# A change to a kernel

A Trainium2 kernel in raw Bass. Each change is traced through the code before it is run; then its result is given, and at the end why.

## The inputs

The reference program's inputs, by name, type and shape:

~~~text
L0_attn_x: float32 [4, 1024, 128]
L0_attn_wq: float32 [1, 128, 128]
L0_attn_wk: float32 [1, 128, 128]
L0_attn_wv: float32 [1, 128, 128]
L0_attn_wo: float32 [1, 128, 128]
L0_ffn_gate_weight: float32 [8, 128]
L0_ffn_W1: float32 [8, 128, 512]
L0_ffn_b1: float32 [8, 512]
L0_ffn_W2: float32 [8, 512, 128]
L0_ffn_b2: float32 [8, 128]
L0_ffn_Ws1: float32 [128, 512]
L0_ffn_bs1: float32 [512]
L0_ffn_Ws2: float32 [512, 128]
L0_ffn_bs2: float32 [128]
~~~

## The kernel

This version passes the check below. Parts that the changes do not touch are left out, as marked.

~~~python
from contextlib import ExitStack
import concourse.bass as bass
from concourse import mybir
ALU = mybir.AluOpType
ACT = mybir.ActivationFunctionType
AX = mybir.AxisListType
F32 = mybir.dt.float32
F32R = mybir.dt.float32r
BF16 = mybir.dt.bfloat16
I32 = mybir.dt.int32
P = 128
EPS = 1e-5
# ... lines 13 to 17 left out
RSQRT_MAGIC = 0x5F3759DF
def moe_layer(nc, x_in, wq_in, wk_in, wv_in, wo_in, gate_in, W1_in, b1_in, W2_in, b2_in,
              Ws1_in, bs1_in, Ws2_in, bs2_in, cos_in, sin_in, out):
    B, T, D = x_in.shape
    E, _, F = W1_in.shape
    assert D == P and F % P == 0 and T % 512 == 0
    TB = T // P
    NT = B * TB
    S = B * T
    NF = F // P
    K_TOP = 2 * S
    CH = 512
    NC = S // CH
    NE = E + 1
# ... lines 32 to 39 stand in the diff
    with ExitStack() as ctx:
        def sb(name, shape, dt):
            return ctx.enter_context(nc.sbuf_tensor(name, shape, dt))
        def pb(name, shape, dt):
            return ctx.enter_context(nc.psum_tensor(name, shape, dt))
        def sem(name):
            return ctx.enter_context(nc.semaphore(name))
        ident = sb("ident", [P, P], F32)
        ident_b = sb("ident_b", [P, P], BF16)
        mask_b = sb("mask_b", [P, P], BF16)
        before_b = sb("before_b", [P, P], BF16)
        ones_b = sb("ones_b", [P, P], BF16)
        pick_b = sb("pick_b", [P, E, P], BF16)
        costab = sb("costab", [P, T], F32)
        sintab = sb("sintab", [P, T], F32)
        w4 = sb("w4", [P, 4, D], F32)
        wvo = sb("wvo", [P, 3, D], F32)
        wp = sb("wp", [P, D], F32)
        rows = sb("rows", [NROWS, P], F32)
        cols = sb("cols", [P, NROWS], F32)
        gw_hi = sb("gw_hi", [P, P], F32R)
# ... lines 61 to 80 stand in the diff
        ra = sb("ra", [P, E, NT], F32)
        rb = sb("rb", [P, E, NT], F32)
        pow2 = sb("pow2", [P, E, NT], I32)
        rs = sb("rs", [P, 2, NT], F32)
        bit = sb("bit", [P, 32], I32)
        found = sb("found", [P, 1], I32)
        cand = sb("cand", [P, 1], I32)
        flag = sb("flag", [P, 1], I32)
        count_b = sb("count_b", [P, 1], BF16)
        count_f = sb("count_f", [P, 2], F32)
        eq_b = sb("eq_b", [P, E * NT], BF16)
        zeros = sb("zeros", [P, E * NT], F32)
        g_parts = sb("g_parts", [P, NT, 3, E], BF16)
        gT = sb("gT", [P, S], BF16)
        lgT = sb("lgT", [P, T], F32)
        w_raw = sb("w_raw", [P, 2, 2 * F], F32)
        w_hi = sb("w_hi", [P, 2, 2 * F], F32R)
        w_lo = sb("w_lo", [P, 2, 2 * F], F32R)
        h = [prob[:].rearrange("p a (f c) -> p (a f) c", c=CH), probT[:].rearrange("p a (f t) c -> p (a f) (t c)", f=2)]
        h_hi = sb("h_hi", [P, 2, NF, CH], F32R)
# ... lines 101 to 108 stand in the diff
        hbank = [big[f // 2][:, (f % 2) * 512:(f % 2) * 512 + 512] for f in range(NF)]
        s_w = sem("attention_weights_loaded")
        s_x = sem("x_loaded")
# ... lines 112 to 120 stand in the diff
        s_max = sem("row_max_ready")
        s_prob = sem("probs_ready")
        s_turn = sem("probs_turned")
        s_probT = sem("turned_probs_copied")
        s_att = sem("attention_tile_summed")
        s_x2 = sem("attention_added")
        s_hi2 = sem("normed2_hi_ready")
        s_lo2 = sem("normed2_lo_ready")
        s_lg = sem("logits_copied")
        s_lgT = sem("logits_turned")
        s_lgc = sem("logits_by_token_ready")
        s_gw = sem("gate_weight_ready")
        s_raw = sem("expert_weights_loaded")
        s_whi = sem("expert_weights_hi_ready")
# ... lines 135 to 141 left out
        s_gbank = sem("gate_rows_spread")
        s_gbc = sem("gate_rows_copied")
        s_gated = sem("expert_step_gated")
        s_acc = sem("expert_step_added")
        s_cnt = sem("count_ready")
        s_tot = sem("count_summed")
        s_gp = sem("gate_parts_ready")
        s_gt = sem("gate_parts_turned")
        s_gTc = sem("gate_parts_copied")
        s_fin = sem("result_turned")
        s_res = sem("result_added")
        s_out = sem("result_stored")
        s_dve = sem("vector_chain")
        s_pool0 = sem("pool_chain")
# ... lines 156 to 168 stand in the diff
            def w1_of(e):
                return W1_in[bass.ds(e, 1), :, :].rearrange("a d f -> d (a f)")
            def w2_of(e):
                return W2_in[bass.ds(e, 1), :, :].rearrange("a (c p) d -> p (a c) d", p=P)
            load_expert(0, Ws1_in, Ws2_in.rearrange("(c p) d -> p c d", p=P))
            sp.wait_ge(s_raw, 32)
            load_expert(1, w1_of(0), w2_of(0))
            with nc.sync.Fori(0, E // 2 - 1) as ep:
                for par in range(2):
                    sp.wait_ge(s_wlo, ep * 2 + (par + 2))
                    load_expert(par, w1_of(ep * 2 + (par + 1)), w2_of(ep * 2 + (par + 1)))
            sp.wait_ge(s_wlo, E)
            load_expert(0, w1_of(E - 1), w2_of(E - 1))
            for b in range(B):
                sp.wait_ge(s_res, b + 1)
                sp.dma_start(out[b, :, :].rearrange("(t p) d -> p t d", p=P),
                             x2[:, b * TB:(b + 1) * TB, :]).then_inc(s_out, 16)
            sp.wait_ge(s_out, 16 * B)
        @block.gpsimd
        def _(pool):
            g = nc.gpsimd
            n = [0]
            def then(ins):
                n[0] += 1
                ins.then_inc(s_pool0, 1)
                pool.wait_ge(s_pool0, n[0])
            then(g.memset(ident[:], 0.0))
            then(g.affine_select(out=ident[:], in_=ident[:], compare_op=ALU.not_equal, fill=1.0, base=0,
                                 pattern=[[-1, P]], channel_multiplier=1))
            g.tensor_copy(ident_b[:], ident[:]).then_inc(s_const, 1)
            then(g.memset(mask_b[:], 0.0))
            g.affine_select(out=mask_b[:], in_=mask_b[:], compare_op=ALU.is_ge, fill=MASKED, base=0,
                            pattern=[[-1, P]], channel_multiplier=1).then_inc(s_const, 1)
            g.memset(ones_b[:], 1.0).then_inc(s_const, 1)
            then(g.memset(before_b[:], 0.0))
            g.affine_select(out=before_b[:], in_=before_b[:], compare_op=ALU.is_ge, fill=1.0, base=0,
                            pattern=[[-1, P]], channel_multiplier=1).then_inc(s_const, 1)
            then(g.memset(pick_b[:], 0.0))
            for part in range(3):
                then(g.affine_select(out=pick_b[:], in_=pick_b[:], compare_op=ALU.not_equal, fill=1.0,
                                     base=-part * E, pattern=[[-1, E], [0, P]], channel_multiplier=1))
            g.memset(gw_hi[:].bitcast(F32), 0.0).then_inc(s_const, 1)
            g.memset(gw_lo[:].bitcast(F32), 0.0).then_inc(s_const, 1)
# ... lines 212 to 223 stand in the diff
                                ALU.subtract).then_inc(s_wlo, 1)
            def accumulate(done, c, par):
                pool.wait_ge(s_gated, done + 1)
                o = outT[:, bass.ds(c * CH, CH)]
                g.tensor_tensor(o, o, gated[:, par, :], ALU.add).then_inc(s_acc, 1)
            split_weights(0, 1)
            split_weights(1, 2)
            pool.wait_ge(s_acc, 2)
            with nc.gpsimd.Fori(0, NC // 2) as cp:
                for j in range(2):
                    accumulate(cp * 2 + j, cp * 2 + j, j)
            def expert(e, par, split):
                for j in range(2):
                    accumulate(e * NC + j, j, j)
                if split:
                    split_weights(1 - par, e + 2)
                with nc.gpsimd.Fori(1, NC // 2) as cp:
                    for j in range(2):
                        accumulate(e * NC + (cp * 2 + j), cp * 2 + j, j)
            with nc.gpsimd.Fori(0, E // 2 - 1) as ep:
                expert(ep * 2 + 1, 1, True)
                expert(ep * 2 + 2, 0, True)
            expert(E - 1, 1, True)
            expert(E, 0, False)
        @block.scalar
        def _(act):
            a = nc.scalar
            H = D // 2
            for j, w in ((0, wq_in), (2, wk_in)):
                w = w.rearrange("h m d -> m (h d)")
                act.dma_start(w4[:, j, :], w).then_inc(s_w, 16)
                act.dma_start(w4[:, j + 1, 0:H], w[:, H:D]).then_inc(s_w, 16)
                act.dma_start(w4[:, j + 1, H:D], w[:, 0:H]).then_inc(s_w, 16)
# ... lines 257 to 262 left out
            act.dma_start(rows[ROWS_GW:NROWS, :], gate_in).then_inc(s_w, 16)
            act.dma_start(costab[:], cos_in).then_inc(s_w, 16)
            act.dma_start(sintab[:], sin_in).then_inc(s_w, 16)
            act.wait_ge(s_w, 15 * 16)
            a.mul(w4[:, 0:2, :], w4[:, 0:2, :], QK_SCALE).then_inc(s_act0, 1)
            act.wait_ge(s_pe0, 1)
            a.copy(wvo[:, 1, :], turn[0][:, 0:P]).then_inc(s_act0, 1)
            act.wait_ge(s_pe0, 2)
            a.copy(cols[:], turn[1][:, 0:NROWS]).then_inc(s_act0, 1)
            act.wait_ge(s_act0, 3)
            act.wait_ge(s_const, 6)
            a.copy(gw_hi[:, 0:E], cols[:, ROWS_GW:NROWS]).then_inc(s_act0, 1)
            act.wait_ge(s_pe0, 3)
            a.copy(wp[:], turn[0][:, 0:P]).then_inc(s_act0, 1)
# ... lines 277 to 307 stand in the diff
                for f in range(NF):
                    act.wait_ge(s_h, s * NF + (f + 1))
                    if after:
                        act.wait_ge(s_hilo, s * 2 + (f // 2 - 3))
                    a.activation(h[par][:, f, :], hbank[f], ACT.Gelu_apprx_tanh,
                                 bias=bias[:, f:f + 1]).then_inc(s_gelu, 1)
                if gates:
                    act.wait_ge(s_gbank, s + (1 - NC))
                    act.wait_ge(s_gated, s - 1)
                    a.copy(gate_bc[:, par, :], summ[0][:]).then_inc(s_gbc, 1)
            position(0, 0, cols[:, 0:NF], False, after=False)
            position(1, 1, cols[:, 0:NF], False, after=False)
            with nc.scalar.Fori(1, NC // 2) as cp:
                for j in range(2):
                    position(cp * 2 + j, j, cols[:, 0:NF], False)
            def expert(e, par, split):
                bias = bias_now[:, par, :]
                a.copy(bias, cols[:, bass.ds(e * NF, NF)]).then_inc(s_bias, 1)
                act.wait_ge(s_bias, e)
                position(e * NC, 0, bias, True)
                position(e * NC + 1, 1, bias, True)
# ... lines 329 to 331 left out
                with nc.scalar.Fori(1, NC // 2) as cp:
                    for j in range(2):
                        position(e * NC + (cp * 2 + j), j, bias, True)
            with nc.scalar.Fori(0, E // 2 - 1) as ep:
                expert(ep * 2 + 1, 1, True)
                expert(ep * 2 + 2, 0, True)
            expert(E - 1, 1, True)
            expert(E, 0, False)
        @block.tensor
        def _(pe):
            t = nc.tensor
            pe.wait_ge(s_const, 9)
            pe.wait_ge(s_w, 15 * 16)
            t.transpose(turn[0][:, 0:P], wvo[:, 0, :], ident[:]).then_inc(s_pe0, 1)
            t.transpose(turn[1][:, 0:NROWS], rows[:], ident[0:NROWS, 0:NROWS]).then_inc(s_pe0, 1)
# ... lines 347 to 424 stand in the diff
                return m
            def hidden(c, s, w, f, first=False):
                if not first:
                    pe.wait_ge(s_gelu, s * NF + (f + 1 - NF))
                at = bass.ds(c * CH, CH)
                split_products(hbank[f], w, f * P, (xT_hi[:, at], xT_lo[:, at]), True, True).then_inc(s_h, 1)
            def output(s, w, par, f):
                if f % 2 == 0:
                    pe.wait_ge(s_hilo, s * 2 + (f // 2 + 1))
                m = split_products(turn[par][:], w, F + f * P, (h_hi[:, par, f, :], h_lo[:, par, f, :]),
                                   f == 0, f == NF - 1)
                if f == NF - 1:
                    m.then_inc(s_y, 1)
            pe.wait_ge(s_wlo, 1)
            for f in range(NF):
                hidden(0, 0, 0, f, first=True)
            def count(n):
                pe.wait_ge(s_cnt, n)
                t.matmul(summ[1][:, 0:1], ones_b[:], count_b[:], start=True, stop=True).then_inc(s_tot, 1)
            with nc.tensor.Fori(0, NBIT // 10) as r:
# ... lines 445 to 465 left out
            t.matmul(summ[0][:, 0:E * NT], before_b[:], eq_b[:], start=True, stop=True)
            t.matmul(summ[0][:, E * NT:2 * E * NT], ones_b[:], eq_b[:], start=True, stop=True).then_inc(s_tot, 1)
            pe.wait_ge(s_gp, 1)
            for n in range(4):
                if n >= 2:
                    pe.wait_ge(s_gTc, n - 1)
                for i in range(NT // 4):
                    m = t.transpose(summ[n % 2][0:3 * E, :].bitcast(BF16)[:, i * P:(i + 1) * P],
                                    g_parts[:, n * (NT // 4) + i, :, :].rearrange("p a e -> p (a e)"), ident_b[:])
                m.then_inc(s_gt, 1)
            def position(e, c, s, w, par, w_before):
# ... lines 477 to 479 left out
                t.matmul(summ[0][:], pick_b[:, bass.ds(e - 1, 1), :].rearrange("p a m -> p (a m)"),
                         gT[:, bass.ds(c * CH, CH)], start=True, stop=True).then_inc(s_gbank, 1)
                for f in range(NF):
                    output(s - 1, w_before, 1 - par, f)
            def expert(e, w):
# ... lines 485 to 487 left out
                with nc.tensor.Fori(1, NC // 2) as cp:
                    for j in range(2):
                        position(e, cp * 2 + j, e * NC + (cp * 2 + j), w, j, w)
            with nc.tensor.Fori(0, E // 2) as ep:
# ... lines 492 to 495 left out
            for b in range(B):
                if b == 0:
                    pe.wait_ge(s_gelu, NE * NC * NF)
                pe.wait_ge(s_acc, 2 + NC * E + 2 * (b + 1))
                if b >= 2:
                    pe.wait_ge(s_res, b - 1)
                for i in range(TB):
                    m = t.transpose(big[b % 2][:, i * P:(i + 1) * P],
                                    outT[:, (b * TB + i) * P:(b * TB + i + 1) * P], ident[:])
                m.then_inc(s_fin, 1)
        @block.vector
        def _(dve):
            vec = nc.vector
            class Chain:
                def __init__(self, base):
                    self.base, self.n = base, 0
                def then(self, ins):
                    self.n += 1
                    ins.then_inc(s_dve, 1)
                    dve.wait_ge(s_dve, self.base + self.n)
            start = Chain(0)
            for n in range(NBIT):
                m = vec.memset(bit[:, n:n + 1], 1 << (NBIT - 1 - n))
            start.then(m)
            start.then(vec.memset(found[:], 0))
            dve.wait_ge(s_act0, 4)
            vec.tensor_tensor(gw_lo[:, 0:E], cols[:, ROWS_GW:NROWS], gw_hi[:, 0:E].bitcast(F32),
# ... lines 523 to 592 stand in the diff
                vec.tensor_copy(h_hi[:, par, fs, :], h[par][:, fs, :]).then_inc(s_hp, 1)
            def lo_part(s, par, half):
                dve.wait_ge(s_hp, s * 2 + (half + 1))
                fs = slice(2 * half, 2 * half + 2)
                vec.tensor_tensor(h_lo[:, par, fs, :], h[par][:, fs, :], h_hi[:, par, fs, :].bitcast(F32),
                                  ALU.subtract).then_inc(s_hilo, 1)
            def gate(s, e, par, slot):
                dve.wait_ge(s_y, s + 1)
                dve.wait_ge(s_acc, s + 1)
                vec.scalar_tensor_tensor(gated[:, par, :], turn[par][:], cols[:, bass.ds(ROWS_B2 + e, 1)],
                                         gate_bc[:, slot, :], ALU.add, ALU.mult).then_inc(s_gated, 1)
            chain = Chain(base)
            hi_part(0, 0, 0)
# ... lines 606 to 608 left out
            dve.wait_ge(s_lgc, B)
            by_token = "p e t -> p t e"
            def spread(v_):
                return v_.unsqueeze(1).to_broadcast([P, E, NT])
            chain.then(vec.tensor_reduce(rs[:, 0, :], lg[:].rearrange(by_token), AX.X, ALU.max))
            chain.then(vec.tensor_tensor(ra[:], lg[:], spread(rs[:, 0, :]), ALU.subtract))
            chain.then(vec.tensor_scalar(ra[:], ra[:], -100.0, None, ALU.max))
            chain.then(vec.tensor_scalar(rb[:], ra[:], LOG2E, ROUND, ALU.mult, ALU.add))
            chain.then(vec.tensor_scalar(rb[:], rb[:], ROUND, -127.0, ALU.subtract, ALU.max))
            chain.then(vec.tensor_scalar(pow2[:], rb[:], 127.0, 8388608.0, ALU.add, ALU.mult))
            chain.then(vec.scalar_tensor_tensor(ra[:], rb[:], -LN2_HI, ra[:], ALU.mult, ALU.add))
            chain.then(vec.scalar_tensor_tensor(ra[:], rb[:], -LN2_LO, ra[:], ALU.mult, ALU.add))
            fact = [1.0, 1.0, 2.0, 6.0, 24.0, 120.0, 720.0, 5040.0]
            chain.then(vec.tensor_scalar(rb[:], ra[:], 1.0 / fact[7], None, ALU.mult))
            for d in range(6, 0, -1):
                chain.then(vec.scalar_tensor_tensor(rb[:], rb[:], 1.0 / fact[d], ra[:], ALU.add, ALU.mult))
            chain.then(vec.scalar_tensor_tensor(rb[:], rb[:], 1.0, pow2[:].bitcast(F32), ALU.add, ALU.mult))
            chain.then(vec.tensor_reduce(rs[:, 0, :], rb[:].rearrange(by_token), AX.X, ALU.add))
            chain.then(vec.reciprocal(rs[:, 1, :], rs[:, 0, :]))
            chain.then(vec.tensor_tensor(lg[:], rb[:], spread(rs[:, 1, :]), ALU.mult))
            flat = "p e t -> p (e t)"
            scores, ra_ = lg[:].rearrange(flat), ra[:].rearrange(flat)
            def bit_try(n, chain):
                b_n = bit[:, bass.ds(n, 1)]
                chain.then(vec.tensor_tensor(cand[:], found[:], b_n, ALU.bitwise_or))
                vec.tensor_scalar(ra_, scores, cand[:].bitcast(F32), None, ALU.is_ge, ALU.add,
                                  accum_out=count_b[:]).then_inc(s_cnt, 1)
            def bit_keep(n, chain):
                dve.wait_ge(s_tot, n + 1)
                chain.then(vec.tensor_scalar(flag[:], summ[1][:, 0:1], float(K_TOP), bit[:, bass.ds(n, 1)],
                                             ALU.is_ge, ALU.mult))
                chain.then(vec.tensor_tensor(found[:], found[:], flag[:], ALU.bitwise_or))
            base += chain.n
            with nc.vector.Fori(0, NBIT // 10) as r:
                chain = Chain(r * 30 + base)
                for j in range(2):
                    s, par = r * 2 + (1 + j), (1 + j) % 2
                    for n, work in enumerate((hi_part, lo_part, hi_part, lo_part, None)):
# ... lines 647 to 652 left out
                assert chain.n == 30
            chain = Chain(base + 3 * NBIT)
            limit = found[:].bitcast(F32)
            vec.tensor_scalar(ra_, scores, limit, None, ALU.is_gt, ALU.add, accum_out=count_b[:]).then_inc(s_cnt, 1)
            vec.tensor_scalar(eq_b[:], scores, limit, None, ALU.is_equal).then_inc(s_cnt, 1)
# ... lines 658 to 662 left out
            before, inside = summ[0][:, 0:E * NT], summ[0][:, E * NT:2 * E * NT]
            chain.then(vec.tensor_tensor_scan(ra_, inside, zeros[:], 0.0, ALU.add, ALU.add))
            chain.then(vec.tensor_tensor(ra_, ra_, inside, ALU.subtract))
            chain.then(vec.tensor_tensor(ra_, ra_, before, ALU.add))
            chain.then(vec.tensor_copy(count_f[:, 0:1], summ[1][:, 0:1]))
            chain.then(vec.tensor_scalar(ra_, ra_, count_f[:, 0:1], float(K_TOP), ALU.add, ALU.is_lt))
            chain.then(vec.tensor_tensor(ra_, ra_, eq_b[:], ALU.mult))
            chain.then(vec.scalar_tensor_tensor(ra_, scores, limit, ra_, ALU.is_gt, ALU.add))
            chain.then(vec.tensor_tensor(ra_, ra_, scores, ALU.mult))
            part = [g_parts[:, :, n, :].rearrange("p t e -> p e t") for n in range(3)]
            chain.then(vec.tensor_copy(part[0], ra[:]))
            chain.then(vec.tensor_tensor(rb[:], ra[:], part[0], ALU.subtract))
            chain.then(vec.tensor_copy(part[1], rb[:]))
            chain.then(vec.tensor_tensor(ra[:], rb[:], part[1], ALU.subtract))
            vec.tensor_copy(part[2], ra[:]).then_inc(s_gp, 1)
            for n in range(4):
                dve.wait_ge(s_gt, n + 1)
                m = vec.tensor_copy(gT[0:3 * E, n * (S // 4):(n + 1) * (S // 4)],
                                    summ[n % 2][0:3 * E, :].bitcast(BF16))
# ... lines 682 to 684 left out
            def position(e, s, par, first):
# ... lines 686 to 688 left out
                if not first:
# ... lines 690 to 694 left out
            def expert(e):
                position(e, e * NC, 0, True)
                position(e, e * NC + 1, 1, False)
                with nc.vector.Fori(1, NC // 2) as cp:
                    for j in range(2):
                        position(e, e * NC + (cp * 2 + j), j, False)
            with nc.vector.Fori(0, E // 2) as ep:
# ... lines 702 to 704 left out
            gate(NE * NC - 1, E, 1, 1)
            for b in range(B):
                dve.wait_ge(s_fin, b + 1)
                o = x2[:, b * TB:(b + 1) * TB, :].rearrange("p t d -> p (t d)")
                vec.tensor_tensor(o, o, big[b % 2][:], ALU.add).then_inc(s_res, 1)
def rotation_tables(T, D, base=10000.0):
    import numpy as np
    half = D // 2
    freqs = np.power(np.float32(base), -np.arange(half, dtype=np.float32) / np.float32(half)).astype(np.float32)
    angles = (freqs[:, None] * np.arange(T, dtype=np.float32)[None, :]).astype(np.float32)
# ... lines 715 to 718 left out
def kernel(**inputs):
# ... lines 720 to 724 left out
    B, T, D = arrays['L0_attn_x'].shape
    arrays['cos'], arrays['sin'] = rotation_tables(T, D)
    args = [nc.dram_tensor(name, a.shape, mybir.dt.from_np(a.dtype), kind="ExternalInput").ap()
            for name, a in arrays.items()]
    args.append(nc.dram_tensor("out", (B, T, D), F32, kind="ExternalOutput").ap())
# ... lines 730 to 732 left out
~~~

## The check

Each version is built for the chip and then run in the instruction-level simulator with its race detector on. The run must end, and the outputs must be finite and agree with the reference within bounds. A version can fail by a data race, a semaphore race, a deadlock, NaN or inf, wrong values, a read of memory that it has not written, or a refusal by the build. The simulator fills memory that was never written with NaN and refuses most reads of bytes that still belong to an earlier tile.

## Change 1, to the kernel above

~~~diff
--- before.py
+++ after.py
@@ -32,8 +32,7 @@
     QK_SCALE = 1.0 / D
     NBIT = 30
     assert NC == 8 and E % 2 == 0 and TB == 8 and NBIT == 5 * (NC - 2)
-    RING = TB + 8
-    R_XN, R_Q, R_QS, R_K, R_KS, R_V, R_S, R_XN2, R_LG = 0, 1, 2, 3, 4, 5, 6, 6 + TB, 7 + TB
+    ORDER = [TB - 1 - n // 2 if n % 2 == 0 else n // 2 for n in range(TB)]
     TURNS = sum((i + 4) // 4 for i in range(TB))
     ROWS_B1, ROWS_B2, ROWS_GW = 0, NE * NF, NE * NF + NE
     NROWS = ROWS_GW + E
@@ -61,20 +60,24 @@
         gw_lo = sb("gw_lo", [P, P], F32R)
         x2 = sb("x2", [P, NT, D], F32)
         xn = sb("xn", [P, TB, D], F32)
+        xn2 = sb("xn2", [P, TB, D], F32)
         xnT = sb("xnT", [P, T], F32)
         q = sb("q", [P, T], F32)
         k = sb("k", [P, T], F32)
-        qk_sin = sb("qk_sin", [P, T], F32)
         v = sb("v", [P, TB, D], F32)
         prob = sb("prob", [P, 2, T], F32)
         probT = sb("probT", [P, 2, TB, P], F32)
         neg_max = sb("neg_max", [P, TB], F32)
         row_sum = sb("row_sum", [P, TB], F32)
         row_inv = sb("row_inv", [P, TB], F32)
-        stats = sb("stats", [P, TB, 6], F32)
-        mv = sb("mv", [P, TB, 2], F32)
-        nw = sb("nw", [P, 4, TB], F32)
-        nwi = sb("nwi", [P, TB], I32)
+        stats = sb("stats", [P, NT, 6], F32)
+        mv = sb("mv", [P, NT, 2], F32)
+        stats2 = sb("stats2", [P, TB, 6], F32)
+        mv2 = sb("mv2", [P, TB, 2], F32)
+        inv1 = sb("inv1", [P, NT], F32)
+        inv2 = sb("inv2", [P, TB], F32)
+        nw = sb("nw", [P, 3, NT], F32)
+        nwi = sb("nwi", [P, NT], I32)
         xT_hi = sb("xT_hi", [P, S], F32R)
         xT_lo = sb("xT_lo", [P, S], F32R)
         lg = sb("lg", [P, E, NT], F32)
@@ -101,8 +104,10 @@
         h_lo = sb("h_lo", [P, 2, NF, CH], F32R)
         bias_now = sb("bias_now", [P, 2, NF], F32)
         gate_bc = sb("gate_bc", [P, 2, CH], F32)
+        nothing_v = sb("nothing_v", [P, 1], F32)
         gated = sb("gated", [P, 2, CH], F32)
         outT = sb("outT", [P, S], F32)
+        q_cos, q_sin, k_cos, k_sin = (outT[:, n * T:(n + 1) * T] for n in range(4))
         big = [pb(f"big{i}", [P, 1024], F32) for i in range(2)]
         turn = [pb(f"turn{i}", [P, 512], F32) for i in range(2)]
         summ = [pb(f"summ{i}", [P, 512], F32) for i in range(2)]
@@ -112,9 +117,16 @@
         s_const = sem("constants_ready")
         s_pe0 = sem("setup_products_done")
         s_act0 = sem("setup_copies_done")
-        s_xn = sem("normed_ready")
-        s_big = sem("scores_slot_filled")
-        s_xnT = sem("normed_turned")
+        s_xr = sem("x_of_later_batches_loaded")
+        s_xn = sem("normed1_ready")
+        s_xn2 = sem("normed2_ready")
+        s_xnp = sem("normed1_turned")
+        s_xnT = sem("normed1_turned_copied")
+        s_xn2p = sem("normed2_turned")
+        s_proj = sem("projection_summed")
+        s_vp = sem("values_summed")
+        s_lgp = sem("logits_summed")
+        s_s = sem("scores_summed")
         s_rot = sem("rotation_part_ready")
         s_qk = sem("query_or_key_ready")
         s_v = sem("values_ready")
@@ -156,13 +168,9 @@
         block = ctx.enter_context(nc.Block())
         @block.sync
         def _(sp):
-            def load_batch(b):
-                sp.dma_start(x2[:, bass.ds(b * TB, TB), :],
-                             x_in[bass.ds(b, 1), :, :].rearrange("a (t p) d -> p (a t) d", p=P)).then_inc(s_x, 16)
-            load_batch(0)
-            with nc.sync.Fori(1, B) as b:
-                sp.wait_ge(s_x, b * 16)
-                load_batch(b)
+            sp.dma_start(x2[:, 0:TB, :], x_in[0, :, :].rearrange("(t p) d -> p t d", p=P)).then_inc(s_x, 16)
+            sp.dma_start(x2[:, TB:NT, :],
+                         x_in[1:B, :, :].rearrange("b (t p) d -> p (b t) d", p=P)).then_inc(s_xr, 16)
             def load_expert(par, w1, w2):
                 sp.dma_start(w_raw[:, par, 0:F], w1).then_inc(s_raw, 16)
                 sp.dma_start(w_raw[:, par, F:2 * F].rearrange("p (c d) -> p c d", d=D), w2).then_inc(s_raw, 16)
@@ -212,12 +220,16 @@
             g.memset(gT[:].bitcast(F32), 0.0).then_inc(s_const, 1)
             g.memset(gate_bc[:, 1, :], 1.0).then_inc(s_const, 1)
             g.memset(zeros[:], 0.0).then_inc(s_const, 1)
+            def add_query(b):
+                pool.wait_ge(s_rot, b * 4 + 2)
+                g.tensor_tensor(q[:], q_cos, q_sin, ALU.add).then_inc(s_qk, 1)
+            add_query(0)
+            with nc.gpsimd.Fori(0, B - 1) as b:
+                pool.wait_ge(s_s, b * TB + TB)
+                add_query(b + 1)
+            pool.wait_ge(s_qk, 2 * B)
             for half in range(2):
                 g.memset(outT[:, half * (S // 2):(half + 1) * (S // 2)], 0.0).then_inc(s_acc, 1)
-            with nc.gpsimd.Fori(0, B) as b:
-                for j, t in enumerate((q, k)):
-                    pool.wait_ge(s_rot, b * 4 + (2 * j + 2))
-                    g.tensor_tensor(t[:], t[:], qk_sin[:], ALU.add).then_inc(s_qk, 1)
             def split_weights(par, n_whi):
                 pool.wait_ge(s_whi, n_whi)
                 g.tensor_tensor(w_lo[:, par, :], w_raw[:, par, :], w_hi[:, par, :].bitcast(F32),
@@ -277,31 +289,50 @@
             def split_weights(par, n_raw):
                 act.wait_ge(s_raw, n_raw)
                 a.copy(w_hi[:, par, :], w_raw[:, par, :]).then_inc(s_whi, 1)
-            with nc.scalar.Fori(0, B) as b:
-                act.wait_ge(s_big, b * RING + (R_XN + 1))
-                a.copy(xnT[:], big[R_XN % 2][:]).then_inc(s_xnT, 1)
-                act.wait_ge(s_big, b * RING + (R_V + 1))
-                a.copy(v[:].rearrange("p t d -> p (t d)"), big[R_V % 2][:]).then_inc(s_v, 1)
+            def turn_copy(b):
+                act.wait_ge(s_xnp, b + 1)
+                a.copy(xnT[:], big[1][:]).then_inc(s_xnT, 1)
+            def hi_copy(b):
+                act.wait_ge(s_xn2p, b + 1)
+                a.copy(xT_hi[:, bass.ds(b * T, T)], big[1][:]).then_inc(s_hi2, 1)
+            def logits_copy(b):
+                act.wait_ge(s_lgp, b + 1)
+                a.copy(lgT[:], big[1][:]).then_inc(s_lg, 1)
+            def exps(b, n):
+                i = ORDER[n]
+                act.wait_ge(s_max, b * TB + (n + 1))
+                a.activation(prob[:, n % 2, 0:(i + 1) * P], big[0][:, 0:(i + 1) * P], ACT.Exp,
+                             bias=neg_max[:, i:i + 1], accum_out=row_sum[:, i:i + 1]).then_inc(s_prob, 1)
+            def batch(b, post, prep):
+                exps(b, 0)
+                act.wait_ge(s_vp, b + 1)
+                a.copy(v[:].rearrange("p t d -> p (t d)"), big[1][:]).then_inc(s_v, 1)
                 used = 0
-                for i in range(TB + 1):
-                    if i < TB:
-                        n = (i + 1) * P
-                        act.wait_ge(s_max, b * TB + (i + 1))
-                        a.activation(prob[:, i % 2, 0:n], big[(R_S + i) % 2][:, 0:n], ACT.Exp,
-                                     bias=neg_max[:, i:i + 1],
-                                     accum_out=row_sum[:, i:i + 1]).then_inc(s_prob, 1)
-                    if i:
-                        j = i - 1
-                        if j >= 2:
-                            act.wait_ge(s_att, b * TB + (j - 1))
-                        for lo in range(0, j + 1, 4):
-                            m = min(4, j + 1 - lo)
-                            act.wait_ge(s_turn, b * TURNS + (used + 1))
-                            a.copy(probT[:, j % 2, lo:lo + m, :].rearrange("p t c -> p (t c)"),
-                                   turn[used % 2][:, 0:m * P]).then_inc(s_probT, 1)
-                            used += 1
-                act.wait_ge(s_big, b * RING + (R_XN2 + 1))
-                a.copy(xT_hi[:, bass.ds(b * T, T)], big[R_XN2 % 2][:]).then_inc(s_hi2, 1)
+                for n in range(TB):
+                    i = ORDER[n]
+                    if n >= 2:
+                        act.wait_ge(s_att, b * TB + (n - 1))
+                    for lo in range(0, i + 1, 4):
+                        m = min(4, i + 1 - lo)
+                        act.wait_ge(s_turn, b * TURNS + (used + 1))
+                        a.copy(probT[:, n % 2, lo:lo + m, :].rearrange("p t c -> p (t c)"),
+                               turn[used % 2][:, 0:m * P]).then_inc(s_probT, 1)
+                        used += 1
+                    if n + 1 < TB:
+                        exps(b, n + 1)
+                    if n == 0 and prep:
+                        turn_copy(b + 1)
+                    if n == 1 and post:
+                        hi_copy(b - 1)
+                    if n == 6 and post:
+                        logits_copy(b - 1)
+            turn_copy(0)
+            batch(0, False, True)
+            with nc.scalar.Fori(1, B - 1) as b:
+                batch(b, True, True)
+            batch(B - 1, True, False)
+            hi_copy(B - 1)
+            logits_copy(B - 1)
             split_weights(0, 32)
             split_weights(1, 64)
             def position(s, par, bias, gates, after=True):
@@ -347,78 +378,116 @@
             pe.wait_ge(s_act0, 2)
             t.matmul(turn[0][:, 0:P], wvo[:, 1, :], wvo[:, 2, :], start=True, stop=True).then_inc(s_pe0, 1)
             pe.wait_ge(s_act0, 5)
-            with nc.tensor.Fori(0, B) as b:
+            def turn_normed(b):
                 for i in range(TB):
-                    pe.wait_ge(s_xn, b * (2 * TB) + (i + 1))
-                    m = t.transpose(big[R_XN % 2][:, i * P:(i + 1) * P], xn[:, i, :], ident[:])
-                m.then_inc(s_big, 1)
-                pe.wait_ge(s_xnT, b + 1)
-                for use, w in ((R_Q, 0), (R_QS, 1), (R_K, 2), (R_KS, 3)):
-                    if use >= R_Q + 2:
-                        pe.wait_ge(s_rot, b * 4 + (use - R_Q - 1))
-                    for c in range(T // 512):
-                        m = t.matmul(big[use % 2][:, c * 512:(c + 1) * 512], w4[:, w, :],
-                                     xnT[:, c * 512:(c + 1) * 512], start=True, stop=True)
-                    m.then_inc(s_big, 1)
-                pe.wait_ge(s_rot, b * 4 + 3)
+                    pe.wait_ge(s_xn, b * TB + (i + 1))
+                    m = t.transpose(big[1][:, i * P:(i + 1) * P], xn[:, i, :], ident[:])
+                m.then_inc(s_xnp, 1)
+            def turn_normed2(b):
                 for i in range(TB):
-                    m = t.matmul(big[R_V % 2][:, i * P:(i + 1) * P], xnT[:, i * P:(i + 1) * P], wp[:],
+                    pe.wait_ge(s_xn2, b * TB + (i + 1))
+                    m = t.transpose(big[1][:, i * P:(i + 1) * P], xn2[:, i, :], ident[:])
+                m.then_inc(s_xn2p, 1)
+            def project(w, slot):
+                for c in range(T // 512):
+                    m = t.matmul(big[slot][:, c * 512:(c + 1) * 512], w4[:, w, :],
+                                 xnT[:, c * 512:(c + 1) * 512], start=True, stop=True)
+                m.then_inc(s_proj, 1)
+            def values():
+                for i in range(TB):
+                    m = t.matmul(big[1][:, i * P:(i + 1) * P], xnT[:, i * P:(i + 1) * P], wp[:],
                                  start=True, stop=True)
-                m.then_inc(s_big, 1)
-                def scores(i):
-                    if i == 0:
-                        pe.wait_ge(s_qk, b * 2 + 2)
-                    elif i == 1:
-                        pe.wait_ge(s_v, b + 1)
-                    else:
-                        pe.wait_ge(s_prob, b * TB + (i - 1))
-                    slot = big[(R_S + i) % 2]
-                    n = (i + 1) * P
-                    for c in range(0, n, 512):
-                        m = min(512, n - c)
-                        t.matmul(slot[:, c:c + m], q[:, i * P:(i + 1) * P], k[:, c:c + m],
-                                 start=True, stop=(c + m < n))
-                    t.matmul(slot[:, i * P:n], ident_b[:], mask_b[:], start=False, stop=True).then_inc(s_big, 1)
+                m.then_inc(s_vp, 1)
+            def logits(b):
+                for c in range(T // 512):
+                    at = bass.ds(b * T + c * 512, 512)
+                    for n, (gg, xx) in enumerate(((gw_hi, xT_hi), (gw_hi, xT_lo), (gw_lo, xT_hi))):
+                        m = t.matmul(big[1][:, c * 512:(c + 1) * 512], gg[:], xx[:, at],
+                                     start=(n == 0), stop=(n == 2))
+                m.then_inc(s_lgp, 1)
+            def turn_logits(b):
+                pe.wait_ge(s_lg, b + 1)
+                for i in range(TB):
+                    m = t.matmul(summ[0][:, 256 + i * E:256 + (i + 1) * E], lgT[:, i * P:(i + 1) * P],
+                                 ident[:, 0:E], start=True, stop=True)
+                m.then_inc(s_lgT, 1)
+            def scores(b, n):
+                i = ORDER[n]
+                for c in range(0, (i + 1) * P, 512):
+                    m = min(512, (i + 1) * P - c)
+                    t.matmul(big[0][:, c:c + m], q[:, i * P:(i + 1) * P], k[:, c:c + m],
+                             start=True, stop=(c + m < (i + 1) * P))
+                t.matmul(big[0][:, i * P:(i + 1) * P], ident_b[:], mask_b[:],
+                         start=False, stop=True).then_inc(s_s, 1)
+            def batch(b, post, prep):
+                pe.wait_ge(s_qk, b * 2 + 2)
+                scores(b, 0)
+                values()
                 used = 0
-                scores(0)
-                for i in range(TB):
-                    if i + 1 < TB:
-                        scores(i + 1)
-                    pe.wait_ge(s_prob, b * TB + (i + 1))
+                for n in range(TB):
+                    i = ORDER[n]
+                    pe.wait_ge(s_prob, b * TB + (n + 1))
                     first = used
                     for lo in range(0, i + 1, 4):
                         if used >= 2:
                             pe.wait_ge(s_probT, b * TURNS + (used - 1))
                         for j in range(lo, min(lo + 4, i + 1)):
                             m = t.transpose(turn[used % 2][:, (j - lo) * P:(j - lo + 1) * P],
-                                            prob[:, i % 2, j * P:(j + 1) * P], ident[:])
+                                            prob[:, n % 2, j * P:(j + 1) * P], ident[:])
                         m.then_inc(s_turn, 1)
                         used += 1
-                    if i >= 2:
-                        pe.wait_ge(s_x2, b * TB + (i - 1))
+                    if n + 1 < TB:
+                        scores(b, n + 1)
+                    if n == 0:
+                        pe.wait_ge(s_v, b + 1)
+                    if n >= 2:
+                        pe.wait_ge(s_x2, b * TB + (n - 1))
                     for j in range(i + 1):
                         if j % 4 == 0:
                             pe.wait_ge(s_probT, b * TURNS + (first + j // 4 + 1))
-                        m = t.matmul(summ[i % 2][:, 0:P], probT[:, i % 2, j, :], v[:, j, :],
+                        m = t.matmul(summ[n % 2][:, 0:P], probT[:, n % 2, j, :], v[:, j, :],
                                      start=(j == 0), stop=(j == i))
                     m.then_inc(s_att, 1)
-                for i in range(TB):
-                    pe.wait_ge(s_xn, b * (2 * TB) + (TB + i + 1))
-                    m = t.transpose(big[R_XN2 % 2][:, i * P:(i + 1) * P], xn[:, i, :], ident[:])
-                m.then_inc(s_big, 1)
-                pe.wait_ge(s_hi2, b + 1)
-                pe.wait_ge(s_lo2, b + 1)
-                for c in range(T // 512):
-                    at = bass.ds(b * T + c * 512, 512)
-                    for n, (gg, xx) in enumerate(((gw_hi, xT_hi), (gw_hi, xT_lo), (gw_lo, xT_hi))):
-                        m = t.matmul(big[R_LG % 2][:, c * 512:(c + 1) * 512], gg[:], xx[:, at],
-                                     start=(n == 0), stop=(n == 2))
-                m.then_inc(s_big, 1)
-                pe.wait_ge(s_lg, b + 1)
-                for i in range(TB):
-                    m = t.matmul(summ[0][:, i * E:(i + 1) * E], lgT[:, i * P:(i + 1) * P], ident[:, 0:E],
-                                 start=True, stop=True)
-                m.then_inc(s_lgT, 1)
+                    if n == 0 and prep:
+                        turn_normed(b + 1)
+                    if n == 1 and post:
+                        if prep:
+                            pe.wait_ge(s_xnT, b + 2)
+                        turn_normed2(b - 1)
+                    if 2 <= n < 6 and prep:
+                        if n == 2:
+                            pe.wait_ge(s_xnT, b + 2)
+                            if post:
+                                pe.wait_ge(s_lo2, b)
+                        else:
+                            pe.wait_ge(s_rot, b * 4 + (n + 2))
+                        project(n - 2, 1)
+                    if n == 6 and post:
+                        pe.wait_ge(s_hi2, b)
+                        pe.wait_ge(s_lo2, b)
+                        if prep:
+                            pe.wait_ge(s_rot, b * 4 + 8)
+                        logits(b - 1)
+                if post:
+                    pe.wait_ge(s_x2, b * TB + (TB - 1))
+                    turn_logits(b - 1)
+            turn_normed(0)
+            pe.wait_ge(s_xnT, 1)
+            project(0, 0)
+            project(1, 1)
+            pe.wait_ge(s_rot, 1)
+            project(2, 0)
+            pe.wait_ge(s_rot, 2)
+            project(3, 1)
+            batch(0, False, True)
+            with nc.tensor.Fori(1, B - 1) as b:
+                batch(b, True, True)
+            batch(B - 1, True, False)
+            turn_normed2(B - 1)
+            pe.wait_ge(s_hi2, B)
+            pe.wait_ge(s_lo2, B)
+            logits(B - 1)
+            turn_logits(B - 1)
             def split_products(out_ap, w, at, xs, first, last):
                 for n, (ww, xx) in enumerate(((w_hi, xs[0]), (w_hi, xs[1]), (w_lo, xs[0]))):
                     m = t.matmul(out_ap, ww[:, w, at:at + P], xx, start=(first and n == 0), stop=(last and n == 2))
@@ -523,70 +592,119 @@
                               ALU.subtract).then_inc(s_gw, 1)
             def tile_of(b, i):
                 return x2[:, bass.ds(b * TB + i, 1), :].rearrange("p a d -> p (a d)")
-            def normalise(b, chain):
-                vec.memset(nw[:, 3, 0:1], 0.0)
-                for i in range(TB):
+            NEWTON = 3 + 3 * 3
+            def inverse_root(out, var, n, chain):
+                w, y, z = nw[:, 0, 0:n], nw[:, 1, 0:n], nw[:, 2, 0:n]
+                chain.then(vec.tensor_scalar(w, var, EPS, None, ALU.add))
+                chain.then(vec.tensor_scalar(nwi[:, 0:n], w.bitcast(I32), 1, None, ALU.logical_shift_right))
+                chain.then(vec.tensor_scalar(y.bitcast(I32), nwi[:, 0:n], -1.0, float(RSQRT_MAGIC), ALU.mult, ALU.add))
+                for r in range(3):
+                    chain.then(vec.tensor_tensor(z, y, w, ALU.mult))
+                    chain.then(vec.scalar_tensor_tensor(z, z, -0.5, y, ALU.mult, ALU.mult))
+                    if r < 2:
+                        chain.then(vec.scalar_tensor_tensor(y, z, 1.5, y, ALU.add, ALU.mult))
+                return vec.scalar_tensor_tensor(out, z, 1.5, y, ALU.add, ALU.mult)
+            def statistics(tiles, chain):
+                for i in tiles:
+                    m = vec.bn_stats(stats[:, i, :], x2[:, i, :])
+                chain.then(m)
+                for i in tiles:
                     m = vec.bn_aggr(mv[:, i, :], stats[:, i, :])
                 chain.then(m)
-                w, y, z = nw[:, 0, :], nw[:, 1, :], nw[:, 2, :]
-                chain.then(vec.tensor_scalar(w, mv[:, :, 1], EPS, None, ALU.add))
-                chain.then(vec.tensor_scalar(nwi[:], w.bitcast(I32), 1, None, ALU.logical_shift_right))
-                chain.then(vec.tensor_scalar(y.bitcast(I32), nwi[:], -1.0, float(RSQRT_MAGIC), ALU.mult, ALU.add))
-                for _ in range(3):
-                    chain.then(vec.tensor_tensor(z, y, w, ALU.mult))
-                    chain.then(vec.scalar_tensor_tensor(z, z, -0.5, y, ALU.mult, ALU.mult))
-                    chain.then(vec.scalar_tensor_tensor(y, z, 1.5, y, ALU.add, ALU.mult))
+            def rotate(j, slot, n):
+                dve.wait_ge(s_proj, n)
+                vec.tensor_tensor((q_cos, q_sin, k_cos, k_sin)[j], big[slot][:], (costab, sintab)[j % 2][:],
+                                  ALU.mult).then_inc(s_rot, 1)
+            def add_key(b):
+                dve.wait_ge(s_rot, b * 4 + 4)
+                vec.tensor_tensor(k[:], k_cos, k_sin, ALU.add).then_inc(s_qk, 1)
+            def row_max(b, n):
+                i = ORDER[n]
+                dve.wait_ge(s_s, b * TB + (n + 1))
+                vec.tensor_reduce(neg_max[:, i:i + 1], big[0][:, 0:(i + 1) * P], AX.X, ALU.max,
+                                  negate=True).then_inc(s_max, 1)
+            def statistics2(b, chain):
                 for i in range(TB):
-                    vec.tensor_scalar(xn[:, i, :], tile_of(b, i), mv[:, i, 0:1], nw[:, 1, i:i + 1],
-                                      ALU.subtract, ALU.mult).then_inc(s_xn, 1)
-            LINKS = 2 * (1 + 1 + 3 + 9) + TB
-            first = start.n
-            with nc.vector.Fori(0, B) as b:
-                chain = Chain(b * LINKS + first)
-                dve.wait_ge(s_x, b * 16 + 16)
+                    m = vec.bn_aggr(mv2[:, i, :], stats2[:, i, :])
+                chain.then(m)
+                chain.then(inverse_root(inv2[:], mv2[:, :, 1], TB, chain))
+            def scale1(b):
                 for i in range(TB):
-                    m = vec.bn_stats(stats[:, i, :], tile_of(b, i))
-                chain.then(m)
-                normalise(b, chain)
-                for use, dst, tab in ((R_Q, q, costab), (R_QS, qk_sin, sintab),
-                                      (R_K, k, costab), (R_KS, qk_sin, sintab)):
-                    dve.wait_ge(s_big, b * RING + (use + 1))
-                    if use == R_KS:
-                        dve.wait_ge(s_qk, b * 2 + 1)
-                    vec.tensor_tensor(dst[:], big[use % 2][:], tab[:], ALU.mult).then_inc(s_rot, 1)
-                def row_max(i):
-                    dve.wait_ge(s_big, b * RING + (R_S + i + 1))
-                    vec.tensor_reduce(neg_max[:, i:i + 1], big[(R_S + i) % 2][:, 0:(i + 1) * P], AX.X, ALU.max,
-                                      negate=True).then_inc(s_max, 1)
-                row_max(0)
+                    vec.tensor_scalar(xn[:, i, :], tile_of(b, i), mv[:, bass.ds(b * TB + i, 1), 0],
+                                      inv1[:, bass.ds(b * TB + i, 1)], ALU.subtract, ALU.mult).then_inc(s_xn, 1)
+            def scale2(b):
                 for i in range(TB):
-                    if i + 1 < TB:
-                        row_max(i + 1)
-                    if i:
-                        dve.wait_ge(s_x2, b * TB + i)
-                    dve.wait_ge(s_prob, b * TB + (i + 1))
-                    chain.then(vec.reciprocal(row_inv[:, i:i + 1], row_sum[:, i:i + 1]))
-                    dve.wait_ge(s_att, b * TB + (i + 1))
-                    vec.scalar_tensor_tensor(tile_of(b, i), summ[i % 2][:, 0:P], row_inv[:, i:i + 1],
-                                             tile_of(b, i), ALU.mult, ALU.add).then_inc(s_x2, 1)
-                    if i:
-                        vec.bn_stats(stats[:, i - 1, :], tile_of(b, i - 1))
-                dve.wait_ge(s_x2, b * TB + TB)
-                vec.memset(nw[:, 3, 0:1], 0.0)
-                chain.then(vec.bn_stats(stats[:, TB - 1, :], tile_of(b, TB - 1)))
-                normalise(b, chain)
-                assert chain.n == LINKS, chain.n
-                dve.wait_ge(s_big, b * RING + (R_XN2 + 1))
+                    vec.tensor_scalar(xn2[:, i, :], tile_of(b, i), mv2[:, i, 0:1], inv2[:, i:i + 1],
+                                      ALU.subtract, ALU.mult).then_inc(s_xn2, 1)
+            def low_part(b):
+                dve.wait_ge(s_xn2p, b + 1)
                 dve.wait_ge(s_hi2, b + 1)
                 at = bass.ds(b * T, T)
-                vec.tensor_tensor(xT_lo[:, at], big[R_XN2 % 2][:], xT_hi[:, at].bitcast(F32),
-                                  ALU.subtract).then_inc(s_lo2, 1)
-                dve.wait_ge(s_big, b * RING + (R_LG + 1))
-                vec.tensor_copy(lgT[:], big[R_LG % 2][:]).then_inc(s_lg, 1)
+                vec.tensor_tensor(xT_lo[:, at], big[1][:], xT_hi[:, at].bitcast(F32), ALU.subtract).then_inc(s_lo2, 1)
+            def logits_by_token(b):
                 dve.wait_ge(s_lgT, b + 1)
                 vec.tensor_copy(lg[:, :, bass.ds(b * TB, TB)],
-                                summ[0][:, 0:TB * E].rearrange("p (t e) -> p e t", e=E)).then_inc(s_lgc, 1)
-            base = first + B * LINKS
+                                summ[0][:, 256:256 + TB * E].rearrange("p (t e) -> p e t", e=E)).then_inc(s_lgc, 1)
+            def batch(b, post, prep, chain):
+                row_max(b, 0)
+                if prep:
+                    dve.wait_ge(s_xnp, b + 1)
+                    scale1(b + 1)
+                if post:
+                    statistics2(b - 1, chain)
+                for n in range(TB):
+                    i = ORDER[n]
+                    if n + 1 < TB:
+                        row_max(b, n + 1)
+                    if n == 0 and post:
+                        scale2(b - 1)
+                    if n == 2 and post:
+                        low_part(b - 1)
+                    if 3 <= n < 7 and prep:
+                        rotate(n - 3, 1, b * 4 + (4 + n - 2))
+                    if n == 7 and prep:
+                        dve.wait_ge(s_s, b * TB + TB)
+                        add_key(b + 1)
+                    if n:
+                        dve.wait_ge(s_x2, b * TB + n)
+                    dve.wait_ge(s_prob, b * TB + (n + 1))
+                    chain.then(vec.reciprocal(row_inv[:, i:i + 1], row_sum[:, i:i + 1]))
+                    dve.wait_ge(s_att, b * TB + (n + 1))
+                    vec.scalar_tensor_tensor(tile_of(b, i), summ[n % 2][:, 0:P], row_inv[:, i:i + 1],
+                                             tile_of(b, i), ALU.mult, ALU.add).then_inc(s_x2, 1)
+                    if n:
+                        vec.bn_stats(stats2[:, ORDER[n - 1], :], tile_of(b, ORDER[n - 1]))
+                dve.wait_ge(s_x2, b * TB + TB)
+                vec.memset(nothing_v[:], 0.0)
+                chain.then(vec.bn_stats(stats2[:, ORDER[TB - 1], :], tile_of(b, ORDER[TB - 1])))
+                vec.memset(nothing_v[:], 0.0)
+                if post:
+                    logits_by_token(b - 1)
+            dve.wait_ge(s_x, 16)
+            statistics(range(TB), start)
+            start.then(inverse_root(inv1[:, 0:TB], mv[:, 0:TB, 1], TB, start))
+            scale1(0)
+            dve.wait_ge(s_xr, 16)
+            statistics(range(TB, NT), start)
+            for j in range(4):
+                rotate(j, j % 2, j + 1)
+            add_key(0)
+            m = inverse_root(inv1[:, TB:NT], mv[:, TB:NT, 1], NT - TB, start)
+            start.then(m)
+            batch(0, False, True, start)
+            LINKS = 1 + NEWTON + TB + 1
+            first = start.n
+            with nc.vector.Fori(1, B - 1) as b:
+                chain = Chain((b - 1) * LINKS + first)
+                batch(b, True, True, chain)
+                assert chain.n == LINKS, chain.n
+            chain = Chain(first + LINKS * (B - 2))
+            batch(B - 1, True, False, chain)
+            statistics2(B - 1, chain)
+            scale2(B - 1)
+            low_part(B - 1)
+            logits_by_token(B - 1)
+            base = chain.base + chain.n
             def hi_part(s, par, half):
                 dve.wait_ge(s_gelu, s * NF + (2 * half + 2))
                 fs = slice(2 * half, 2 * half + 2)
~~~

### Trace

1. Hunks in order.
 - Constants: RING and R_* go; ORDER = [7,0,6,1,5,2,4,3] for TB = 8.
 - SBUF: `xn2`, `stats2`, `mv2`, `inv1`, `inv2`, `nothing_v` added, `qk_sin` removed; `stats`, `mv`, `nw`, `nwi` sized by NT. `q_cos..k_sin` alias `outT`, quarters of T columns.
 - Semaphores: `s_big` is split into `s_xnp`, `s_xn2p`, `s_proj`, `s_vp`, `s_lgp`, `s_s`; `s_xr` and `s_xn2` added.
 - SP: two loads of x. Pool: adds the query only, zeroes `outT` afterwards.
 - ACT, PE, DVE: the batch loop is pipelined; big[0] holds scores, big[1] everything else, summ[0] columns 256 up the turned logits.

2. Sizes. NC = 8 and CH = 512 give S = 4096; TB = 8 gives T = 1024, B = 4, NT = 32. Added per partition: `xn2` 4096 B, the small tensors about 2.5 KiB; removed: `qk_sin` 4096 B. Growth is near 2.5 KiB. Four quarters of T make 4096 columns, exactly `outT`.

3. ORDER and TURNS. Sum of (i+4)//4 is 4*1+4*2 = 12 in any order. Turn buffers alternate by `used`; 12 is even, so parity survives batches.

4. Start. PE waits `s_xn` 1..8, transposes into big[1], `s_xnp`=1. ACT copies `xnT`. project(0,0) to big[0], project(1,1) to big[1]; the latter follows `s_xnT`≥1, so the copy has left big[1]. project(2,0) waits `s_rot`≥1, project(3,1) waits `s_rot`≥2. DVE rotates after `s_proj` 1..4. Closed.

5. First scores: `s_qk`≥2 needs Pool's query add and DVE's key add. Could `s_qk`≥2 be met by other increments? At b=0 there is one from each engine; Pool's second add waits `s_s`≥8, so no. add_key(0) waits `s_rot`≥4, hence big[0] is read out before scores. values() overwrites big[1]: rotate 3 done as well. Closed.

6. big[0] within a batch. scores(b,n+1) is issued after `s_prob`≥n+1, and ACT's exp waited `s_max` n+1, so both readers of tile n are finished. At a batch boundary scores(b+1,0) follows `s_prob` 8(b+1), waited at n=7. Does DVE read big[0] while ACT does? row_max(b,n+1) waits `s_s` n+2, which follows exp n. Closed.
 Masking: for i=7, c=0 (m=512, stop False as 512<1024), c=512 start True stop False, wait: `c + m < (i+1)*P` is 1024<1024, False, then the mask matmul accumulates in that bank. This keeps the previous form. For i=0 one 128-column group, same.

7. big[1] in a middle batch, b=1.
 - values after `s_qk`≥4; last earlier content is project(3) of batch 0, read by rotate 3, `s_rot`≥8 implied by add_key. But logits(b-1) content came later in batch 1 at n=6, read by logits_copy; the next values() comes after turn_logits, which waits `s_lg`≥b. Closed. In batch 0 project(3) is n=5 and nothing follows.
 - turn_normed(2) at n=0 after `s_v`≥2. Closed.
 - turn_normed2(0) at n=1 after `s_xnT`≥3. Closed; in the last batch prep is False, and `s_v` covers it.
 - project(0) at n=2 waits `s_xnT` b+2 and `s_lo2`≥b; low_part waits `s_hi2`, so both readers are out.
 - n=3,4,5 wait `s_rot` b*4+5, 6, 7: the preceding rotations. n=6: `s_rot` b*4+8, then logits.
 - After the loop, turn_normed2(3) follows turn_logits(2), which waited `s_lg`≥3. logits(3) waits `s_hi2` and `s_lo2` of 4.
 Does low_part read big[1] against ACT's read? It waits `s_hi2`. Closed.

8. `xnT` reuse: turn_copy(b+1) overwrites it after `s_xnp`≥b+2, whose transposes complete after values(b) and the batch-b projections, PE being in order. `xn`: scale1(b+1) waits `s_xnp`≥b+1, and batch b's transposes are done. `xn2`: scale2(b-1) is overwritten in batch b; the former transposes finished before `s_xn2p` b-1, waited by low_part(b-2). Closed.

9. DVE rotations against the aliases. rotate for b+1 at n=3 writes `q_cos`; Pool's add_query(b) must have read it. It precedes `s_qk` 2b+2, PE waited that before scores(b,0), and `s_proj` increments follow. `k_cos` likewise. Pool's add_query(b+1) writes `q` after `s_s`≥8b+8, all scores of b done; it also waits `s_rot` (b+1)*4+2. add_key(b+1) waits `s_s`≥8b+8 and `s_rot`≥4b+8. Could `s_qk`≥2b+2 be ambiguous? All earlier increments are complete by then, and next ones wait on later scores. `s_rot` is only from DVE. Pool memsets after `s_qk`≥8, all reads done. Closed.

10. Deadlock run at n. PE n=0: turn of prob, scores 1, `s_v`, output, turn_normed(b+1) needs `s_xn`. DVE issues scale1 after row_max(b,0), waiting `s_xnp`≥b+1, earlier. Good. PE n=1 needs `s_xn2`: DVE issues scale2 in its n=0 before waiting `s_prob`; row_max(b,1) waits scores 1, issued before. PE n=1 `s_xnT` b+2: ACT turn_copy at n=0 after exps(b,1). Fine.
 PE n=2 `s_lo2`≥b: DVE n=2 low_part after row_max(b,3), which waits scores 3, issued at PE n=2 before that wait. hi_copy at ACT n=1 follows exps(b,2), needing row_max 2. Fine. But ACT n=1 reaches hi_copy needing turn_normed2, issued at PE n=1. Fine.
 DVE n=3 row_max(4) needs scores 4, PE n=3 before project(1), which waits `s_rot` 4b+5, from DVE n=3 rotate 0 after `s_proj` of PE n=2. Fine. DVE n=6 rotate 3 needs PE n=5's project. PE n=6's `s_rot` 4b+8: DVE n=6 issues it after row_max 7, scores 7 issued. Then ACT logits_copy at n=6 after exps 7: fine. PE n=2's `s_x2`≥b*8+1 precedes the output. No cycle.

11. `probT` waits: ACT n≥2 waits `s_att` n-1. PE's exps overwrite prob[n%2]: exps(b,n+1) writes prob[(n+1)%2], read by transposes of n-1, which ACT covered by `s_turn` of n-1. Across batches also covered. Turn buffers: PE waits `s_probT` used-1 when used≥2; for the first two of a batch, the preceding outputs waited all `s_probT`. Closed.

12. `v`: copied at batch b after `s_vp`; earlier outputs precede that on PE. summ: outputs n≥2 wait `s_x2` n-1; at n=0,1 of batch b+1? With post, turn_logits waited `s_x2` 8b+7 only. Output n=0 writes summ[0], last used by n=6, covered. Output n=1 writes summ[1], read by DVE for n=7, count 8b+8. PE at n=1 has no `s_x2` wait. But n=1 waits `s_prob` b+1 n=1, i.e. `s_max` 8(b+1)+2, a DVE increment after row_max(b+1,1), and DVE waited `s_x2`≥8b+8 beforehand. Closed. For n=0 after batch 0 (no turn_logits): exps(1,0) needs row_max(1,0), after the same wait. Closed.

13. summ[0] logits at 256 up: same bank as output n=6 or, next, n=0. turn_logits waits `s_x2` 8b+7, so DVE's read of summ[0] is done. DVE reads logits_by_token at batch end, before row_max(b+1,0); output n=0 of the next batch depends on it via `s_s`/`s_max`. Does `s_max` imply completion of that copy? The scalar_tensor_tensor wait does not cover logits_by_token, which has only `s_lgc`; the following row_max does not wait on it. In-order DVE with its increment order lies between; the Trainium skill states strict FIFO for DVE and that the next op starts after the pipe empties. Same-engine order then closes it: `s_max` fires after the earlier copy.

14. DVE chain. inverse_root count: 3 + 3+3+2 = 11, plus the last = 12 = NEWTON. batch: statistics2 1 + 12, TB reciprocals, final 1: 1+12+8+1 = 22 = LINKS. Base: batch 0 used `start`, so first = start.n. Last chain base first+2*22. Good. statistics2 reads `stats2`: tiles 0..6 of ORDER are bn_stats without increments, last in chain. `nw` in statistics2 against deferred inv1: chained. scale1(b+1) at batch 0 reads `inv1` tail after `start.then`. `mv2`, `inv2` reuse by next statistics2: scale2 is earlier on the same engine, and DVE's own `s_dve` waits on the chained reciprocals after it cover its reads.
 statistics uses chained last only; earlier bn_stats to bn_aggr are older ones, covered by FIFO. bn_stats on tile n-1 waits `s_x2`≥n. 

15. Cross-engine x2: scale2(b-1) reads after `s_x2`; SP final store unchanged. Residual add to batch b tiles follows scale1(b) and statistics on the same engine, with DVE's own `s_dve` waits on chained instructions between. Loads: `s_xr` waited.

16. bn_stats of the final tile reads after `s_x2`≥8b+8; `row_sum` reads follow `s_prob`. ACT's exps(b+1,0) writes row_sum[7] after `s_max`, later than reciprocal. `neg_max` likewise. `lgT`: logits_copy(b-1) overwrites it after `s_lgp`, following turn_logits(b-2) on PE. Later, `summ[0]` use after `s_lgc`≥B: the count uses summ[1] first; summ[0] follows through `s_cnt`. big reused by hidden after `s_wlo`≥1: Pool's split needs ACT's `s_whi`, after logits_copy(3). DVE's reads of big[1] precede via `s_lo2`. `turn[par]` output follows `s_hilo`. `h` aliases prob/probT: gelu writes prob after ACT's own reads and PE's transposes, which complete before `s_h`. Closed.

17. Forecast: no fault survives. The riskiest new access is the output at n=1 into summ[1] with no `s_x2` wait in PE; `dve.wait_ge(s_x2, b * TB + TB)` ahead of the next row_max closes it. Residual doubt lies in space and the unprinted lines.

Verdict before the run: it passes the check (chance of passing: 77 in 100).

### Result

The version passed the check.

## Why change 1 passed

A near version failed with a data race:

~~~text
PsumBankConflict: PSUM bank conflict (core 0): DVE READ(big1) and the earlier PE WRITE(big1) both use PSUM bank 2, partitions 0-31, and nothing orders them: the earlier instruction is PE instruction #87 and engine DVE is only synchronized with PE instructions through #84.
Prior Instruction I-1438 :  PE Matmult wait:S[rotation_part_ready]>=4 out=[dt.float32@big1_set:[[1024, 128], [1, 512]]] in=[dt.float32@xnT_set:[[1024, 128], [1, 512]], dt.float32@w4_set+128:[[512, 128], [1, 128]]] start_tensor_calc=True stop_tensor_calc=True tile_size=(128, 128) tile_position=(0, 0) 
[cut]
~~~

From that version to this one:

~~~diff
--- before.py
+++ after.py
@@ -461,5 +461,5 @@
                                 pe.wait_ge(s_lo2, b)
                         else:
-                            pe.wait_ge(s_rot, b * 4 + (2 + n - 1))
+                            pe.wait_ge(s_rot, b * 4 + (n + 2))
                         project(n - 2, 1)
                     if n == 6 and post:
@@ -470,4 +470,5 @@
                         logits(b - 1)
                 if post:
+                    pe.wait_ge(s_x2, b * TB + (TB - 1))
                     turn_logits(b - 1)
             turn_normed(0)
~~~

`big[1]` is handed between PE and DVE at each projection for the next batch, and at n = 3, 4 and 5 one line guards its reuse by PE: `pe.wait_ge(s_rot, b * 4 + (n + 2))`. `project(n - 2, 1)` must wait until the previous projection's rotation has read `big[1]`. Once PE has passed the `s_qk` wait at the top of `batch(b, ...)`, `s_rot` stands at 4b + 4. So at n = 3 the value that proves the first rotation for batch b + 1 is 4b + 5, and n = 4 and 5 need 4b + 6 and 4b + 7. The printed line gives exactly these.

The near version's `b * 4 + (2 + n - 1)` gives 4b + 4 at n = 3, which the earlier rotations had already met. Its message shows this: a PE matmul with `wait:S[rotation_part_ready]>=4`, reading `xnT` and `w4_set+128` (w = 1) and writing the first 512 columns of `big1`. That is `project(1, 1)` with b = 0. The DVE read is likely `rotate(0, 1, 5)`, though the message does not name it. DVE was synchronized with PE only through #84, and the write is #87. The diff's other line, the `s_x2` wait before `turn_logits`, guards `summ[0]`, which this message does not concern.

The rule comes from the message: one bank, two engines, nothing ordering them. The Trainium skill's page on PSUM likewise says that the hardware does not arbitrate such accesses. No chip run is shown.

The trace in hindsight. The forecast was right. Step 7 decided it: "n=3,4,5 wait `s_rot` b*4+5, 6, 7: the preceding rotations" is the guard the near version lacked.

False steps:
- Step 2, "Growth is near 2.5 KiB": `xn2` and `qk_sin` cancel at 4096 B each, and the rest adds 576 + 192 + 192 + 64 + 128 + 32 + 256 + 96 + 4 = 1540 B.
- Step 6, "c=0 (m=512, stop False as 512<1024)": `stop=(c + m < (i+1) * P)` is True there and False at c = 512.
- Step 11, "PE's exps overwrite prob": `exps` runs on ACT.
- Step 16, "after ACT's own reads": in this phase ACT only writes `prob` and `probT`; PE reads them.

Step 13 leans on the pipe emptying, while the skill's VectorE page also says an instruction not held starts earlier. The pass settles the space doubt in step 17 for the build.

To carry over. When a pipelined loop reuses one PSUM buffer for successive products and guards it with a semaphore that counts the reads, compute what the semaphore already holds on entering the loop body, and check that each wait exceeds it by at least the reads that must finish first.
